# A change to a kernel

A Trainium2 kernel in raw Bass. Each change is traced through the code before it is run; then its result is given, and at the end why.

## The reference

~~~python
import numpy as np
import jax
import jax.numpy as jnp
def _softmax(x, axis=-1):
    return jax.nn.softmax(x, axis=axis)
def _gelu(x):
    return jax.nn.gelu(x, approximate=True)
def _silu(x):
    return jax.nn.silu(x)
def _sigmoid(x):
    return jax.nn.sigmoid(x)
def _layernorm(x, axis=-1, eps=1e-05):
    m = jnp.mean(x, axis=axis, keepdims=True)
    v = jnp.var(x, axis=axis, keepdims=True)
    return (x - m) / jnp.sqrt(v + eps)
def _scatter_add(tgt, idx, src, axis=0):
    return tgt.at[idx].add(src)
def _segment_sum(src, seg, n):
    return jax.ops.segment_sum(src, seg, n)
kernel_name = 'mk_macaron_d1_jaxref_r8_c8e35f'
def setup_inputs(seed: int=0):
    np.random.seed(seed)
    _w = jnp.asarray
    def _L0_attn_setup():
        import jax, jax.numpy as jnp
        import numpy as np
        DIM = 128
        def _circ_conv(x, key):
            D = x.shape[-1]
            return jnp.fft.irfft(jnp.fft.rfft(x, axis=-1) * jnp.fft.rfft(key), n=D, axis=-1)
        def _circ_corr(x, key):
            D = x.shape[-1]
            return jnp.fft.irfft(jnp.fft.rfft(x, axis=-1) * jnp.conj(jnp.fft.rfft(key)), n=D, axis=-1)
        key = jax.random.key(seed)
        k0, k1, k2 = jax.random.split(key, 3)
        B, T, D = (4, 256, DIM)
        x = jax.random.normal(k0, (B, T, D), dtype=jnp.float32)
        bind_key = jax.random.normal(k1, (D,), dtype=jnp.float32) * 0.02
        unbind_key = jax.random.normal(k2, (D,), dtype=jnp.float32) * 0.02
        gate = jnp.ones((1,), dtype=jnp.float32)
        decay = jnp.asarray(0.9, dtype=jnp.float32)
        return {'x': x, 'bind_key': bind_key, 'unbind_key': unbind_key, 'gate': gate, 'decay': decay}
    _L0_attn_in = _L0_attn_setup()
    def _L0_ffn_setup():
        import jax, jax.numpy as jnp
        import numpy as np
        B, T, C, H, E = (1, 32, 128, 256, 8)
        STD = 0.02
        key = jax.random.key(seed)
        ks = jax.random.split(key, 8)
        f32 = jnp.float32
        return {'x': jax.random.normal(ks[0], (B, T, C), f32), 'up': jax.random.normal(ks[1], (E, H, C), f32) * STD, 'gate': jax.random.normal(ks[2], (E, H, C), f32) * STD, 'down': jax.random.normal(ks[3], (E, C, H), f32) * STD, 'router': jax.random.normal(ks[4], (E, C), f32) * STD, 'w_up_s': jax.random.normal(ks[5], (H, C), f32) * STD, 'w_gate_s': jax.random.normal(ks[6], (H, C), f32) * STD, 'w_down_s': jax.random.normal(ks[7], (C, H), f32) * STD}
    _L0_ffn_in = _L0_ffn_setup()
    _d = {'L0_attn_x': _L0_attn_in['x'], 'L0_attn_bind_key': _L0_attn_in['bind_key'], 'L0_attn_unbind_key': _L0_attn_in['unbind_key'], 'L0_attn_gate': _L0_attn_in['gate'], 'L0_attn_decay': _L0_attn_in['decay'], 'L0_ffn_up': _L0_ffn_in['up'], 'L0_ffn_gate': _L0_ffn_in['gate'], 'L0_ffn_down': _L0_ffn_in['down'], 'L0_ffn_router': _L0_ffn_in['router'], 'L0_ffn_w_up_s': _L0_ffn_in['w_up_s'], 'L0_ffn_w_gate_s': _L0_ffn_in['w_gate_s'], 'L0_ffn_w_down_s': _L0_ffn_in['w_down_s']}
    _x0 = _d['L0_attn_x']
    _d['L0_attn_x'] = jax.random.normal(jax.random.fold_in(jax.random.key(seed), 1), (16, 256, 128), dtype=_x0.dtype)
    del _x0
    return _d
def reference(L0_attn_x, L0_attn_bind_key, L0_attn_unbind_key, L0_attn_gate, L0_attn_decay, L0_ffn_up, L0_ffn_gate, L0_ffn_down, L0_ffn_router, L0_ffn_w_up_s, L0_ffn_w_gate_s, L0_ffn_w_down_s):
    def _L0_attn_ref(x, bind_key, unbind_key, gate, decay):
        import jax, jax.numpy as jnp
        import numpy as np
        DIM = 128
        def _circ_conv(x, key):
            D = x.shape[-1]
            return jnp.fft.irfft(jnp.fft.rfft(x, axis=-1) * jnp.fft.rfft(key), n=D, axis=-1)
        def _circ_corr(x, key):
            D = x.shape[-1]
            return jnp.fft.irfft(jnp.fft.rfft(x, axis=-1) * jnp.conj(jnp.fft.rfft(key)), n=D, axis=-1)
        B, T, D = x.shape
        bound = _circ_conv(x, bind_key)
        d = jax.nn.sigmoid(decay)
        pos = jnp.arange(T, dtype=x.dtype)
        diff = pos[:, None] - pos[None, :]
        causal = diff >= 0
        decay_matrix = jnp.where(causal, d ** jnp.maximum(diff, 0.0), 0.0)
        hologram = jnp.einsum('ts,bsd->btd', decay_matrix, bound)
        retrieved = _circ_corr(hologram, unbind_key)
        return x + gate * retrieved
    def _L0_ffn_ref(x, up, gate, down, router, w_up_s, w_gate_s, w_down_s):
        import jax, jax.numpy as jnp
        import numpy as np
        B, T, C, H, E = (1, 32, 128, 256, 8)
        STD = 0.02
        b, t, c = x.shape
        x_ = x.reshape(b * t, c)
        logits = x_ @ router.T
        idx = jnp.argmax(logits, axis=-1)
        onehot = jax.nn.one_hot(idx, router.shape[0], dtype=x.dtype)
        u = jnp.einsum('bc,ehc->ebh', x_, up)
        g = jnp.einsum('bc,ehc->ebh', x_, gate)
        h = jax.nn.silu(g) * u
        ye = jnp.einsum('ebh,ech->ebc', h, down)
        y = jnp.einsum('ebc,be->bc', ye, onehot)
        ys = jax.nn.silu(x_ @ w_gate_s.T) * (x_ @ w_up_s.T) @ w_down_s.T
        return (y + ys).reshape(b, t, c)
    x = L0_attn_x
    x = x + 0.5 * _L0_ffn_ref(_layernorm(x, axis=-1), L0_ffn_up, L0_ffn_gate, L0_ffn_down, L0_ffn_router, L0_ffn_w_up_s, L0_ffn_w_gate_s, L0_ffn_w_down_s)
    x = x + _L0_attn_ref(_layernorm(x, axis=-1), L0_attn_bind_key, L0_attn_unbind_key, L0_attn_gate, L0_attn_decay)
    x = x + 0.5 * _L0_ffn_ref(_layernorm(x, axis=-1), L0_ffn_up, L0_ffn_gate, L0_ffn_down, L0_ffn_router, L0_ffn_w_up_s, L0_ffn_w_gate_s, L0_ffn_w_down_s)
    return x
_drawn_inputs = setup_inputs
def setup_inputs(seed=0):
    import zlib
    import numpy as np
    out = dict(_drawn_inputs(seed))
    spreads = {}
    factors = {'L0_ffn_up': 8.0,
     'L0_ffn_gate': 8.0,
     'L0_ffn_down': 8.0,
     'L0_ffn_router': 8.0,
     'L0_ffn_w_up_s': 8.0,
     'L0_ffn_w_gate_s': 8.0,
     'L0_ffn_w_down_s': 8.0}
    for name, (base, spread) in spreads.items():
        noise = np.random.default_rng([zlib.crc32(name.encode()), seed]).standard_normal(out[name].shape)
        drawn = base * np.exp(spread * noise) if base else spread * noise
        out[name] = jnp.asarray(drawn.astype(out[name].dtype))
    for name, factor in factors.items():
        out[name] = (out[name] * factor).astype(out[name].dtype)
    return out
~~~

## The kernel

This version passes the check below. Parts that the changes do not touch are left out, as marked.

~~~python
from contextlib import ExitStack
import concourse.bass as bass
from concourse import mybir
ALU = mybir.AluOpType
ACT = mybir.ActivationFunctionType
AX = mybir.AxisListType
F32 = mybir.dt.float32
BF16 = mybir.dt.bfloat16
I32 = mybir.dt.int32
P = 128
C = 128
E = 8
SHARED = E
H = 256
HH = H // P
B, T = 16, 256
N = B * T
NT = N // P
TPG = 4
G = NT // TPG
GC = TPG * P
ROW = C + 4
CAP = N + P
X_LOADS = ((0, 1), (1, 2), (2, 4), (4, G))
AHEAD = 3
NB = NT + E - 1
NBL = NB + 1
BU = 8
PAIRS = NBL // 2
LOADS = NBL // BU
WR = 4
AHEAD_UP = 3
AHEAD_DOWN = 2
DUMP = N + E * P
PADS_SP = 5
EPS = 1e-05
DOWN = HH
SHARED_PARTS = [(0, 0)] + [part for g in range(G) for part in ((g, 1), (g + 1, 0), (g, DOWN)) if part[0] < G]
PER_STEP = 2
EARLY = PER_STEP * (G - 1)
LATE = EARLY + 5
ROUTE_STEPS = 7
RSTD_STEPS = 2
LATE_ROWS = 4
SQRT_MAGIC = 0x5F3759DF
NEWTON = 3
NEWTON_STEPS = 2 + 3 * NEWTON + 1
N_CONST = 9
N_TABLE_CONST = 5 + BU
def build(nc, x_in, gu_in, dn_in, router_in, bind_in, unbind_in, gate_in, decay_in, out):
    x_dram = x_in.rearrange("b t c -> (b t) c").rearrange("(i p) c -> p i c", p=P)
    out_dram = out.rearrange("b t c -> (b t) c").rearrange("(i p) c -> p i c", p=P)
    dispatched = nc.dram_tensor("dispatched", [E * CAP, ROW], F32, kind="Internal")
    returned = nc.dram_tensor("returned", [DUMP * (E + 1), C], F32, kind="Internal")
    returned_tiles = returned[0:N, :].rearrange("(i p) c -> p i c", p=P)
    with ExitStack() as ctx:
        def sb(name, shape, dt=F32):
            return ctx.enter_context(nc.sbuf_tensor(name, shape, dt))
        def sem(name):
            return ctx.enter_context(nc.semaphore(name))
        gu = sb("gu", [P, E + 1, 2 * H])
        dn = sb("dn", [P, E + 1, HH, C])
        routerT = sb("routerT", [P, E])
        ident = sb("ident", [P, P])
        before = sb("before", [P, P], BF16)
        ones = sb("ones", [P, P], BF16)
        region = sb("region", [P, E], BF16)
        prefer = sb("prefer", [P, TPG * E])
        pad_base = sb("pad_base", [P, E])
        upto = sb("upto", [P, E, E])
        block_no = sb("block_no", [P, NBL])
        block_dump = sb("block_dump", [P, NBL])
        minus_half = sb("minus_half", [P, TPG])
# ... lines 74 to 79 left out
        decay = sb("decay", [P, 2])
        keep = sb("keep", [P, GC])
        xres = sb("xres", [P, NT, C])
        xn = sb("xn", [P, NT, ROW])
        xa = sb("xa", [P, 2 * TPG, C])
        xnT = sb("xnT", [P, G, GC])
        scanned = sb("scanned", [P, 2, GC])
        st = {k: sb("st_" + k, [P, TPG, 6]) for k in "fa"}
        mv = {k: sb("mv_" + k, [P, NT, 2]) for k in "fa"}
        var = {k: sb("var_" + k, [P, NT]) for k in "fa"}
        minus_mean = {k: sb("minus_mean_" + k, [P, NT]) for k in "fa"}
        scale = {k: sb("scale_" + k, [P, NT]) for k in "fa"}
        shift = {k: sb("shift_" + k, [P, NT]) for k in "fa"}
        scale_more = sb("scale_more", [P, NT])
        guess = sb("guess", [P, LATE_ROWS * TPG], I32)
        step_y = sb("step_y", [P, LATE_ROWS * TPG])
        top = sb("top", [P, TPG])
# ... lines 97 to 128 left out
        ey = sb("ey", [P, NBL, C])
        back = ey
        bank = [ctx.enter_context(nc.psum_tensor(f"bank{i}", [P, GC], F32)) for i in range(8)]
        tp = {"f": bank[0], "a": bank[1]}
# ... lines 133 to 135 left out
        LOG, RANK, TOT = slice(0, TPG * E), slice(TPG * E, 2 * TPG * E), slice(2 * TPG * E, (2 * TPG + 1) * E)
        const_made = sem("const_made")
        table_const = sem("table_const")
        const_chain = sem("const_chain")
        x_in = [sem(f"x_in{i}") for i in range(len(X_LOADS))]
        router_ready, small_in = sem("router_ready"), sem("small_in")
        shared_in, experts_in = sem("shared_in"), sem("experts_in")
# ... lines 143 to 160 left out
        pads_at = sem("pads_at")
        tabs, table_ready = sem("tabs"), sem("table_ready")
        pad_sent = sem("pad_sent")
        back_in = [sem(f"back_in{k}") for k in range(G)]
        x1_done = sem("x1_done")
        scan_done, mixed = sem("scan_done"), sem("mixed")
        selfed, x2_done = sem("selfed"), sem("x2_done")
        blk_in = [sem(f"blk_in{b}") for b in range(NBL)]
        blk_out = sem("blk_out")
        blk_tok = sem("blk_tok")
        blk_turn, blk_xT = sem("blk_turn"), sem("blk_xT")
        blk_wgu = sem("blk_wgu")
        blk_gu, blk_silu, blk_mul = sem("blk_gu"), sem("blk_silu"), sem("blk_mul")
        blk_dn, blk_y = sem("blk_dn"), sem("blk_y")
        x3_done, stored = sem("x3_done"), sem("stored")
        block = ctx.enter_context(nc.Block())
        def tiles(buf, k):
            return buf[:, k * TPG:(k + 1) * TPG, :]
        def cols(buf, k):
            return buf[:, k * TPG:(k + 1) * TPG]
        def tile(buf, i):
            return buf[:, bass.ds(i, 1), :].rearrange("p a c -> p (a c)")
        def by_tile(ap):
            return ap.rearrange("p (t e) -> p t e", t=TPG)
        def valid(k):
            return 0 <= k < G
        def steps(body, ahead):
            for k in range(-ahead, G):
                body(k)
        def parts_at(k, i):
            return SHARED_PARTS[PER_STEP * (k - 1) + i:][:1] if 1 <= k < G else []
        def parts_done(last, down):
            return sum((part == DOWN) == down for g, part in SHARED_PARTS[:last])
        def expert_of(digits, b):
            return digits >> 3 * (b % BU) & E - 1
        def y_of(b):
            return bank[2 + b % 2][:, 0:C]
        def load_digits(eng, i):
            return eng.value_load(tab_exp[0:1, i:i + 1], min_val=0, max_val=E ** BU - 1)
        def send_pads(eng, experts):
            for e in experts:
                row = eng.value_load(pad_row[0:1, e:e + 1], min_val=0, max_val=E * CAP - P)
                eng.dma_start(dispatched[bass.ds(row, P), :], pads[:, e, :]).then_inc(pad_sent, 16)
        def by_newton(kind, n):
            return kind == "f" and G - LATE_ROWS <= n < G
        def rstd_count(kind, n):
            return (n - LATE_ROWS if kind == "f" and n >= G else n) * RSTD_STEPS
        def wait_pos(eng, s, value):
            if value > 0:
                eng.wait_ge(s, value)
        @block.sync
        def _(sp):
            def load_x(i):
                lo, hi = X_LOADS[i]
                sp.dma_start(xres[:, lo * TPG:hi * TPG, :], x_dram[:, lo * TPG:hi * TPG, :]).then_inc(x_in[i], 16)
            load_x(0)
            load_x(1)
            sp.dma_start(routerT[:], router_in).then_inc(router_ready, 16)
            sp.dma_start(gu[:, SHARED, :], gu_in[:, SHARED, :]).then_inc(shared_in, 16)
            sp.dma_start(dn[:, SHARED, :, :], dn_in[:, SHARED, :, :]).then_inc(shared_in, 16)
            load_x(2)
            for key, hank in ((bind_in, hank_b), (unbind_in, hank_u)):
                windows = bass.AP(key.tensor, 0, [[1, P], [1, P]])
                sp.dma_start(hank[:], windows).then_inc(small_in, 16)
            sp.dma_start(gate[:], gate_in.partition_broadcast(P)).then_inc(small_in, 16)
            sp.dma_start(decay[:, 0:1], decay_in.partition_broadcast(P)).then_inc(small_in, 16)
            load_x(3)
            sp.dma_start(gu[:, 0:E, :], gu_in[:, 0:E, :]).then_inc(experts_in, 16)
            sp.dma_start(dn[:, 0:E, :, :], dn_in[:, 0:E, :, :]).then_inc(experts_in, 16)
            def block_row(b):
                return sp.value_load(tab_row[0:1, b:b + 1], min_val=0, max_val=E * CAP - P)
            sp.wait_ge(table_const, N_TABLE_CONST)
            for f in range(2):
                sp.wait_ge(pads_at, f + 1)
                send_pads(sp, range(0, PADS_SP))
                sp.wait_ge(table_ready, f + 1)
                rows = [block_row(b) for b in range(2)]
                sp.wait_ge(pad_sent, 16 * E * (f + 1))
                sp.wait_ge(sent, 16 * NT * (f + 1))
                for b in range(NBL):
                    row = rows[b] if b < 2 else block_row(b)
                    sp.dma_start(xs[:, b, :], dispatched[bass.ds(row, P), :]).then_inc(blk_in[b], 16)
                sp.wait_ge(blk_out, 16 * NB * (f + 1))
                for k in range(G):
                    sp.dma_start(tiles(back, k),
                                 returned_tiles[:, k * TPG:(k + 1) * TPG, :]).then_inc(back_in[k], 16)
            sp.wait_ge(stored, 16 * G)
        @block.gpsimd
        def _(pool):
            chained = [0]
            small = dict(allow_small_or_imprecise_dtypes=True)
            def chain(ins):
                chained[0] += 1
                ins.then_inc(const_chain, 1)
                pool.wait_ge(const_chain, chained[0])
            chain(nc.gpsimd.memset(ident[:], 0.0))
            nc.gpsimd.affine_select(out=ident[:], in_=ident[:], compare_op=ALU.not_equal, fill=1.0, base=0,
                                    pattern=[[-1, P]], channel_multiplier=1).then_inc(const_made, 1)
            nc.gpsimd.memset(minus_half[:], -0.5).then_inc(const_made, 1)
            nc.gpsimd.memset(minus_one[:], -1.0).then_inc(const_made, 1)
            nc.gpsimd.iota(xn[:, :, C:C + 1].bitcast(I32), [[P, NT], [0, 1]], base=0, channel_multiplier=1,
                           **small).then_inc(const_made, 1)
            last_row = pool.to_reg(E * CAP - 1)
            last_back = pool.to_reg(DUMP * (E + 1) - 1)
            def rstd(kind, n, k):
                s = rstd_done[kind]
                pool.wait_ge(stats[kind], n + 1)
                sc = cols(scale[kind], k)
                nc.gpsimd.tensor_tensor(sc, cols(var[kind], k), minus_half[:], ALU.pow).then_inc(s, 1)
                pool.wait_ge(s, rstd_count(kind, n) + 1)
                if kind == "a":
                    nc.gpsimd.tensor_tensor(cols(scale_more, k), sc, minus_one[:], ALU.subtract)
                nc.gpsimd.tensor_tensor(cols(shift[kind], k), sc, cols(minus_mean[kind], k),
                                        ALU.mult).then_inc(s, 1)
            def scatter(f, k):
                pool.wait_ge(slotted, f * G + k + 1)
                for i in range(k * TPG, (k + 1) * TPG):
                    nc.gpsimd.indirect_dma_start(
                        dispatched[:, :], bass.IndirectOffsetOnAxis(slot[:, i:i + 1], 0),
                        xn[:, i, :], None, bounds_check=last_row).then_inc(sent, 16)
            def first_ffn(k):
                if valid(k + AHEAD) and not by_newton("f", k + AHEAD):
                    rstd("f", k + AHEAD, k + AHEAD)
                if valid(k):
                    scatter(0, k)
            def middle(k):
                if valid(k + 4):
                    rstd("a", k + 4, k + 4)
                if valid(k + 2):
                    rstd("f", G + k + 2, k + 2)
                if valid(k):
                    scatter(1, k)
            def experts(f):
                def tokens(pair):
                    pool.wait_ge(blk_turn, f * PAIRS + pair + 1)
                    two = slice(2 * pair, 2 * pair + 2)
                    nc.gpsimd.tensor_tensor(token[:, two], xs[:, two, C].bitcast(I32), to_replica[:, two],
                                            ALU.add).then_inc(blk_tok, 1)
                def send(b):
                    pool.wait_ge(blk_tok, f * PAIRS + b // 2 + 1)
                    pool.wait_ge(blk_y, f * NB + b + 1)
                    nc.gpsimd.indirect_dma_start(
                        returned[:, :], bass.IndirectOffsetOnAxis(token[:, b:b + 1], 0),
                        ey[:, b, :], None, bounds_check=last_back).then_inc(blk_out, 16)
                pool.wait_ge(table_ready, f + 1)
                tokens(0)
                for b in range(NB):
                    if b % 2 == 0 and b + 2 < NBL:
                        tokens(b // 2 + 1)
                    send(b)
            nc.gpsimd.iota(pad_base[:], [[CAP, E]], base=0, channel_multiplier=0, **small).then_inc(table_const, 1)
            nc.gpsimd.iota(block_no[:], [[1, NBL]], base=0, channel_multiplier=0, **small).then_inc(table_const, 1)
            nc.gpsimd.iota(block_dump[:], [[DUMP, NBL]], base=0, channel_multiplier=0,
                           **small).then_inc(table_const, 1)
            for u in range(BU):
                nc.gpsimd.memset(digit[:, u:u + 1], float(E ** u)).then_inc(table_const, 1)
            chain(nc.gpsimd.memset(upto[:], 1.0))
            nc.gpsimd.affine_select(out=upto[:], in_=upto[:], compare_op=ALU.is_ge, fill=0.0, base=0,
                                    pattern=[[1, E], [-1, E]], channel_multiplier=0).then_inc(table_const, 1)
            chain(nc.gpsimd.memset(pads[:], 0.0))
            nc.gpsimd.iota(pads[:, :, C:C + 1].bitcast(I32), [[P, E], [0, 1]], base=N, channel_multiplier=1,
                           **small).then_inc(table_const, 1)
            pool.wait_ge(const_made, 3)
            first_ffn(-AHEAD)
            nc.gpsimd.memset(xn[:, :, C + 1:ROW], 0.0).then_inc(const_made, 1)
            chain(nc.gpsimd.memset(ones[:], 1.0))
            nc.gpsimd.affine_select(out=before[:], in_=ones[:], compare_op=ALU.is_gt, fill=0.0, base=0,
                                    pattern=[[1, P]], channel_multiplier=-1).then_inc(const_made, 1)
            nc.gpsimd.iota(by_tile(prefer[:]), [[0, TPG], [-1, E]], base=E, channel_multiplier=0,
                           **small).then_inc(const_made, 1)
            nc.gpsimd.iota(region[:], [[CAP // P, E]], base=0, channel_multiplier=0, **small).then_inc(const_made, 1)
            nc.gpsimd.memset(chosen[:, 0, TPG, :], 0.0).then_inc(const_made, 1)
            for k in range(1 - AHEAD, 1):
                first_ffn(k)
# ... lines 335 to 340 left out
        def _(act):
            def norm(kind, n, k, dst, at):
                if by_newton(kind, n):
                    act.wait_ge(late_rstd, 1)
                else:
                    act.wait_ge(rstd_done[kind], rstd_count(kind, n) + RSTD_STEPS)
                for t in range(TPG):
                    i = k * TPG + t
                    nc.scalar.activation(dst[:, at * TPG + t, 0:C], xres[:, i, :], ACT.Identity,
                                         bias=shift[kind][:, i:i + 1],
                                         scale=scale[kind][:, i:i + 1]).then_inc(normed[kind], 1)
            def add_self(k):
                act.wait_ge(normed["a"], (k + 1) * TPG)
                for i in range(k * TPG, (k + 1) * TPG):
                    last = nc.scalar.activation(xres[:, i, :], xres[:, i, :], ACT.Identity,
                                                bias=shift["a"][:, i:i + 1], scale=scale_more[:, i:i + 1])
                last.then_inc(selfed, 1)
            def evac_rows(n):
                act.wait_ge(turned["f"], n + 1)
                wait_pos(act, gu_done, (n - G + 1) * HH)
                nc.scalar.activation(xnT[:, n % G, :], tp["f"][:], ACT.Copy).then_inc(xnT_ready, 1)
            def shared(f, g, part):
                if part < HH:
                    silu_half(f * G + g, part)
            def silu_half(n, h):
                act.wait_ge(gu_done, n * HH + h + 1)
                wait_pos(act, mult_done, (n - 1) * HH + h + 1)
                nc.scalar.activation(sg[:, h, :], g_ps[h][:], ACT.Silu).then_inc(silu_done, 1)
            def front(f, k):
# ... lines 370 to 378 left out
                if f == 1 and valid(k + 3):
                    wait_pos(act, turned["a"], k + 2)
                    norm("a", k + 3, k + 3, xa, (k + 3) % 2)
                for g, part in parts_at(k, 1):
                    shared(f, g, part)
                if k == G - 1:
                    act.wait_ge(pads_at, f + 1)
                    send_pads(act, range(PADS_SP, E))
            digits = [None]
            def copy_up(b):
                if b % BU == 0:
                    digits[0] = load_digits(act, b // BU)
                nc.scalar.activation(wgu[:, b % WR, :], tile(gu, expert_of(digits[0], b)),
                                     ACT.Copy).then_inc(blk_wgu, 1)
            def before_experts(f):
                for g, part in SHARED_PARTS[EARLY:LATE - 1]:
                    shared(f, g, part)
                wait_pos(act, blk_gu, f * NB)
                act.wait_ge(experts_in, 16 * 2)
                act.wait_ge(table_ready, f + 1)
                for b in range(AHEAD_UP):
                    copy_up(b)
                shared(f, *SHARED_PARTS[LATE - 1])
            def experts(f):
                def evac_pair(pair):
                    act.wait_ge(blk_turn, f * PAIRS + pair + 1)
                    nc.scalar.activation(xsT[:, pair % 2, :, :],
                                         bank[pair % 2][:, 0:2 * P].rearrange("p (s c) -> p s c", s=2),
                                         ACT.Copy).then_inc(blk_xT, 1)
                def silu(b):
                    act.wait_ge(blk_gu, f * NB + b + 1)
                    nc.scalar.activation(eg[:, b % WR, :], bank[4 + b % WR][:, 0:H], ACT.Silu).then_inc(blk_silu, 1)
                evac_pair(0)
# ... lines 412 to 421 left out
            def first_ffn(k):
                front(0, k)
                if k == 0:
                    act.wait_ge(small_in, 16 * 4)
                    nc.scalar.activation(decay[:, 1:2], decay[:, 0:1], ACT.Tanh, scale=0.5).then_inc(tanh_done, 1)
            nc.scalar.preload_act_table(ACT.Silu)
            steps(first_ffn, 1)
            before_experts(0)
            experts(0)
            for g, part in SHARED_PARTS[LATE:]:
                shared(0, g, part)
            steps(lambda k: front(1, k), 3)
            before_experts(1)
            experts(1)
            for g, part in SHARED_PARTS[LATE:]:
                shared(1, g, part)
            for k in range(G):
                act.wait_ge(x3_done, k + 1)
                act.dma_start(out_dram[:, k * TPG:(k + 1) * TPG, :], tiles(xres, k)).then_inc(stored, 16)
        @block.vector
        def _(dve):
            def stats_of(kind, n, k):
                wait_pos(dve, stats[kind], n)
                for t in range(TPG):
                    moments(kind, k, t)
                aggregate(kind, n, k)
            def moments(kind, k, t):
                nc.vector.bn_stats(st[kind][:, t, :], xres[:, k * TPG + t, :]).then_inc(bn_done[kind], 1)
            def aggregate(kind, n, k):
                done, m = bn_done[kind], tiles(mv[kind], k)
                dve.wait_ge(done, n * (TPG + 1) + TPG)
                for t in range(TPG):
                    last = nc.vector.bn_aggr(m[:, t, :], st[kind][:, t, :])
                last.then_inc(done, 1)
                dve.wait_ge(done, (n + 1) * (TPG + 1))
                nc.vector.tensor_scalar(cols(var[kind], k), m[:, :, 1], EPS, None, ALU.add)
                nc.vector.tensor_scalar(cols(minus_mean[kind], k), m[:, :, 0], -1.0, None,
                                        ALU.mult).then_inc(stats[kind], 1)
            def newton_step(i):
                late = slice((G - LATE_ROWS) * TPG, NT)
                v, y = var["f"][:, late], scale["f"][:, late]
                if i == 0:
                    dve.wait_ge(stats["f"], G)
                    nc.vector.tensor_scalar(guess[:], v.bitcast(I32), 1, None,
                                            ALU.logical_shift_right).then_inc(newton, 1)
                    return
                dve.wait_ge(newton, i)
                if i == 1:
                    nc.vector.tensor_scalar(y.bitcast(I32), guess[:], -1.0, float(SQRT_MAGIC), ALU.mult,
                                            ALU.add).then_inc(newton, 1)
                elif i == NEWTON_STEPS - 1:
                    nc.vector.tensor_tensor(shift["f"][:, late], y, minus_mean["f"][:, late],
# ... lines 474 to 479 left out
                else:
                    nc.vector.scalar_tensor_tensor(out=y, in0=step_y[:], scalar=1.5, in1=y,
                                                   op0=ALU.add, op1=ALU.mult).then_inc(newton, 1)
            def add_half(k, what, done):
                nc.vector.scalar_tensor_tensor(out=tiles(xres, k), in0=what, scalar=0.5, in1=tiles(xres, k),
                                               op0=ALU.mult, op1=ALU.add).then_inc(done, 1)
            def add_back(f, k, done):
                dve.wait_ge(back_in[k], 16 * (f + 1))
                dve.wait_ge(half_done, f * G + k + 1)
                add_half(k, tiles(back, k), done)
            def scan(k):
                dve.wait_ge(turned["a"], k + 1)
                wait_pos(dve, mixed, k - 1)
                nc.vector.tensor_tensor_scan(scanned[:, k % 2, :], keep[:], tp["a"][:], 0.0, ALU.mult,
                                             ALU.add).then_inc(scan_done, 1)
            def add_retrieved(k):
                dve.wait_ge(mixed, k + 1)
                dve.wait_ge(selfed, k + 1)
                nc.vector.tensor_tensor(tiles(xres, k), by_tile(tp["a"][:]), tiles(xres, k),
                                        ALU.add).then_inc(x2_done, 1)
                dve.wait_ge(x2_done, k + 1)
            def shared(f, g, part):
                if part < HH:
                    mult(f * G + g, part)
                else:
                    add_shared(f * G + g, g)
            def mult(n, h):
                dve.wait_ge(silu_done, n * HH + h + 1)
                wait_pos(dve, down_done, n - 1)
                nc.vector.tensor_tensor(hs[:, n % 2, h, :], sg[:, h, :], u_ps[h][:], ALU.mult).then_inc(mult_done, 1)
            def add_shared(n, k):
                dve.wait_ge(down_done, n + 1)
                add_half(k, by_tile(o_ps[:]), half_done)
            def choose(n, q, kind, m, k, root=False):
                step = [0]
                def link(ins):
                    step[0] += 1
                    ins.then_inc(route, 1)
                    if valid(k) and step[0] <= TPG:
                        moments(kind, k, step[0] - 1)
                    if root:
                        newton_step(step[0] - 1)
                    dve.wait_ge(route, n * ROUTE_STEPS + step[0])
# ... lines 523 to 532 left out
                with nc.allow_low_precision("whole numbers up to NT"):
                    nc.vector.tensor_reduce(chosen[:, 1 - q, TPG, :], chosen[:, q, :, :].rearrange("p t e -> p e t"),
                                            AX.X, ALU.add).then_inc(route, 1)
                if valid(k):
                    aggregate(kind, m, k)
            def place_rows(n, k, q):
                dve.wait_ge(ranked, n + 1)
                wait_pos(dve, slotted, n)
                nc.vector.tensor_tensor(place[:], by_tile(rt[:, RANK]), chosen[:, q, 0:TPG, :],
                                        ALU.mult).then_inc(route, 1)
                dve.wait_ge(route, (n + 1) * ROUTE_STEPS)
                with nc.allow_low_precision("whole numbers"):
                    nc.vector.tensor_reduce(cols(slot, k), place[:], AX.X, ALU.add).then_inc(slotted, 1)
            def front(f, k):
                n, q = f * G + k, k % 2
                kind, later = ("f", G - 1 if k == 1 else G) if f == 0 else ("a", k + 4)
                if f == 0 and k == -AHEAD:
                    dve.wait_ge(x_in[0], 16)
                    stats_of("f", 0, 0)
                if f == 0 and k == 1 - AHEAD:
                    dve.wait_ge(x_in[1], 16)
                    stats_of("f", 1, 1)
                if f == 0 and k == 2 - AHEAD:
                    dve.wait_ge(x_in[2], 16)
                    stats_of("f", 2, 2)
                    stats_of("f", 3, 3)
# ... lines 559 to 571 left out
                if f == 0 and k == 0:
                    dve.wait_ge(x_in[3], 16)
                    for late in range(G - LATE_ROWS, G - 1):
                        stats_of("f", late, late)
# ... lines 576 to 579 left out
            def before_experts(f):
                block_experts()
                tables()
                for g, part in SHARED_PARTS[EARLY:LATE - 1]:
                    shared(f, g, part)
                first_weights(f)
                shared(f, *SHARED_PARTS[LATE - 1])
            def add_first(k):
                if valid(k + 4):
                    add_back(0, k + 4, x1_done)
                    dve.wait_ge(x1_done, k + 5)
                    if k < 0:
                        stats_of("a", k + 4, k + 4)
            def middle(k):
                if valid(k + 2):
                    scan(k + 2)
                add_first(k)
                front(1, k)
                if k < -2:
                    shared(0, *SHARED_PARTS[k + 2])
            def pads_behind(f):
                dve.wait_ge(totals, f + 1)
                if f == 0:
                    dve.wait_ge(table_const, N_TABLE_CONST)
                wait_pos(dve, table_ready, f)
                nc.vector.tensor_tensor(pad_row[:], rt[:, TOT], pad_base[:], ALU.add).then_inc(pads_at, 1)
            tab_steps = [0]
            def link(ins):
                tab_steps[0] += 1
                ins.then_inc(tabs, 1)
                dve.wait_ge(tabs, tab_steps[0])
# ... lines 611 to 624 left out
            def tables():
                link(nc.vector.tensor_tensor(past_n[:], past[:], unused[:].unsqueeze(1).to_broadcast([P, NBL, E]),
                                             ALU.mult))
                link(nc.vector.tensor_reduce(blk_from[:], past_n[:], AX.X, ALU.add))
                link(nc.vector.scalar_tensor_tensor(out=to_replica[:], in0=real_blk[:], scalar=float(-DUMP),
                                                    in1=block_dump[:], op0=ALU.mult, op1=ALU.add))
                link(nc.vector.tensor_tensor(packed[:], blk_exp[:].rearrange("p (j s) -> p j s", s=BU),
                                             digit[:].unsqueeze(1).to_broadcast([P, LOADS, BU]), ALU.mult))
                with nc.allow_low_precision("whole numbers below 2 ** 24"):
                    link(nc.vector.tensor_reduce(tab_exp[:], packed[:], AX.X, ALU.add))
                nc.vector.scalar_tensor_tensor(out=tab_row[:], in0=real_blk[:], scalar=float(P), in1=blk_from[:],
                                               op0=ALU.mult, op1=ALU.add).then_inc(table_ready, 1)
            digits = [None]
            def copy_down(b):
                if b % BU == 0:
                    digits[0] = load_digits(dve, b // BU)
                nc.vector.tensor_copy(wdn[:, b % WR, :], tile(dn[:].rearrange("p e h c -> p e (h c)"),
                                                              expert_of(digits[0], b)))
            def first_weights(f):
                wait_pos(dve, blk_dn, f * NB)
                dve.wait_ge(experts_in, 16 * 2)
                dve.wait_ge(table_ready, f + 1)
                for b in range(AHEAD_DOWN):
                    copy_down(b)
            def experts(f):
                def mul(b):
                    dve.wait_ge(blk_silu, f * NB + b + 1)
                    nc.vector.tensor_tensor(eh[:, b % WR, :], eg[:, b % WR, :], bank[4 + b % WR][:, H:2 * H],
                                            ALU.mult).then_inc(blk_mul, 1)
                def evac_y(b):
                    dve.wait_ge(blk_dn, f * NB + b + 1)
                    nc.vector.tensor_copy(ey[:, b, :], y_of(b)).then_inc(blk_y, 1)
                mul(0)
                for b in range(NB):
# ... lines 659 to 665 left out
            def prepare_attention():
                dve.wait_ge(mix_raw, 1)
                nc.vector.tensor_scalar(mix[:], tp["a"][:, 0:C], gate[:], None, ALU.mult).then_inc(setup, 1)
                dve.wait_ge(tanh_done, 1)
                nc.vector.tensor_scalar(decay[:, 0:1], decay[:, 1:2], 0.5, 0.5, ALU.mult, ALU.add).then_inc(setup, 1)
                nc.vector.memset(keep[:], 1.0).then_inc(setup, 1)
                dve.wait_ge(setup, 3)
                nc.vector.tensor_scalar(keep[:], keep[:], decay[:, 0:1], None, ALU.mult).then_inc(setup, 1)
                dve.wait_ge(setup, 4)
                nc.vector.memset(keep[:].rearrange("p (b t) -> p b t", t=T)[:, :, 0], 0.0).then_inc(setup, 1)
                dve.wait_ge(setup, 5)
            def first_ffn(k):
                front(0, k)
                if k == 2:
                    prepare_attention()
# ... lines 681 to 683 left out
            experts(0)
            for g, part in SHARED_PARTS[LATE:-2]:
                shared(0, g, part)
            steps(middle, 4)
            before_experts(1)
            experts(1)
            for g, part in SHARED_PARTS[LATE:-1]:
                shared(1, g, part)
            for k in range(G):
                add_back(1, k, x3_done)
                if k == 2:
                    shared(1, *SHARED_PARTS[-1])
        @block.tensor
        def _(pe):
            def turn(kind, n, src, at, free):
                wait_pos(pe, free, n)
                for t in range(TPG):
                    pe.wait_ge(normed[kind], n * TPG + t + 1)
                    last = nc.tensor.transpose(tp[kind][:, t * P:(t + 1) * P], src[:, at * TPG + t, 0:C], ident[:])
                last.then_inc(turned[kind], 1)
            def shared(f, g, part):
                n = f * G + g
                if part < HH:
                    gate_up(n, g, part)
                else:
                    down(n)
            def gate_up(n, g, h):
                pe.wait_ge(xnT_ready, n + 1)
                wait_pos(pe, mult_done, (n - 1) * HH + h + 1)
                for ps, at in ((g_ps[h], h * P), (u_ps[h], H + h * P)):
                    last = nc.tensor.matmul(ps[:], gu[:, SHARED, at:at + P], xnT[:, g, :], start=True, stop=True)
                last.then_inc(gu_done, 1)
            def down(n):
                pe.wait_ge(mult_done, (n + 1) * HH)
                wait_pos(pe, half_done, n)
                for t in range(TPG):
                    for h in range(HH):
                        last = nc.tensor.matmul(o_ps[:, t * C:(t + 1) * C], hs[:, n % 2, h, t * P:(t + 1) * P],
                                                dn[:, SHARED, h, :], start=(h == 0), stop=(h == HH - 1))
                last.then_inc(down_done, 1)
            def front(f, k):
                n, q = f * G + k, k % 2
                if n == 1:
                    pe.wait_ge(shared_in, 16 * 2)
                for g, part in parts_at(k, 0):
                    shared(f, g, part)
                if valid(k):
                    if n == 0:
                        pe.wait_ge(router_ready, 16)
                        pe.wait_ge(const_made, N_CONST)
                    pe.wait_ge(xnT_ready, n + 1)
                    wait_pos(pe, route, n * ROUTE_STEPS)
                    for t in range(TPG):
                        last = nc.tensor.matmul(rt[:, t * E:(t + 1) * E], xnT[:, k, t * P:(t + 1) * P], routerT[:],
                                                start=True, stop=True)
                    last.then_inc(logits, 1)
                if f == 1 and valid(k + 2):
                    pe.wait_ge(scan_done, k + 3)
                    for t in range(TPG):
                        last = nc.tensor.matmul(tp["a"][:, t * C:(t + 1) * C], scanned[:, q, t * P:(t + 1) * P],
                                                mix[:], start=True, stop=True)
                    last.then_inc(mixed, 1)
                for g, part in parts_at(k, 1):
                    shared(f, g, part)
                if valid(k + 1):
                    turn("f", n + 1, xn, k + 1, xnT_ready)
                if valid(k):
                    pe.wait_ge(route, n * ROUTE_STEPS + ROUTE_STEPS - 1)
                    if k == G - 1:
                        count_all()
                    ranks = by_tile(rt[:, RANK])
                    nc.tensor.matmul(ranks, before[:], chosen[:, q, 0:TPG, :], start=True, stop=False)
                    for t in range(TPG - 1):
                        nc.tensor.matmul(ranks[:, t + 1:TPG, :], ones[:],
                                         chosen[:, q, t:t + 1, :].to_broadcast([P, TPG - 1 - t, E]),
                                         start=False, stop=False)
                    nc.tensor.matmul(ranks, ones[:], chosen[:, q, TPG:TPG + 1, :].to_broadcast([P, TPG, E]),
                                     start=False, stop=False)
                    nc.tensor.matmul(ranks, ones[:], region[:].unsqueeze(1).to_broadcast([P, TPG, E]),
                                     start=False, stop=True).then_inc(ranked, 1)
                if f == 1 and valid(k + 3):
                    turn("a", k + 3, xa, 1 - q, x2_done)
            def count_all():
                nc.tensor.matmul(rt[:, TOT], ones[:], chosen[:, G % 2, TPG, :], start=True,
                                 stop=True).then_inc(totals, 1)
            def experts(f):
                def turn_pair(pair):
                    for t in range(2):
                        pe.wait_ge(blk_in[2 * pair + t], (f + 1) * 16)
                        last = nc.tensor.transpose(bank[pair % 2][:, t * P:(t + 1) * P], xs[:, 2 * pair + t, 0:C],
                                                   ident[:])
                    last.then_inc(blk_turn, 1)
                def gate_up_block(b):
                    if b % 2 == 0:
                        pe.wait_ge(blk_xT, f * PAIRS + b // 2 + 1)
                    if b % 2 or b < AHEAD_UP:
                        pe.wait_ge(blk_wgu, f * NB + b + 1)
                    for i in range(2 * HH):
                        last = nc.tensor.matmul(bank[4 + b % WR][:, i * P:(i + 1) * P],
                                                wgu[:, b % WR, i * P:(i + 1) * P], xsT[:, b // 2 % 2, b % 2, :],
                                                start=True, stop=True)
                    last.then_inc(blk_gu, 1)
                def down_block(b):
                    pe.wait_ge(blk_mul, f * NB + b + 1)
                    for h in range(HH):
                        last = nc.tensor.matmul(y_of(b), eh[:, b % WR, h * P:(h + 1) * P],
                                                wdn[:, b % WR, h * C:(h + 1) * C],
                                                start=(h == 0), stop=(h == HH - 1))
                    last.then_inc(blk_dn, 1)
                pe.wait_ge(table_ready, f + 1)
                turn_pair(0)
                pe.wait_ge(half_done, f * G + parts_done(LATE, down=True))
                pe.wait_ge(mult_done, f * G * HH + parts_done(LATE, down=False))
                gate_up_block(0)
                for b in range(NB):
# ... lines 799 to 808 left out
            def first_ffn(k):
                front(0, k)
                if k == 1:
                    pe.wait_ge(small_in, 16 * 4)
                    nc.tensor.matmul(tp["a"][:, 0:C], hank_u[:], hank_b[:], start=True, stop=True).then_inc(mix_raw, 1)
            pe.wait_ge(const_made, 1)
            steps(first_ffn, 1)
            for g, part in SHARED_PARTS[EARLY:LATE]:
# ... lines 817 to 828 left out
def kernel(L0_attn_x, L0_attn_bind_key, L0_attn_unbind_key, L0_attn_gate, L0_attn_decay, L0_ffn_up, L0_ffn_gate,
# ... lines 830 to 833 left out
    def a(x):
        return np.asarray(x)
# ... lines 836 to 852 left out
    ins = [nc.dram_tensor("in_" + name, v.shape, mybir.dt.from_np(v.dtype), kind="ExternalInput").ap()
           for name, v in arrays.items()]
    out = nc.dram_tensor("out", (B, T, C), F32, kind="ExternalOutput").ap()
# ... lines 856 to 859 left out
~~~

## The check

Each version is built for the chip and then run in the instruction-level simulator with its race detector on. The run must end, and the outputs must be finite and agree with the reference within bounds. A version can fail by a data race, a semaphore race, a deadlock, NaN or inf, wrong values, a read of memory that it has not written, or a refusal by the build. The simulator fills memory that was never written with NaN and refuses most reads of bytes that still belong to an earlier tile.

## Change 1, to the kernel above

~~~diff
--- before.py
+++ after.py
@@ -48,11 +48,12 @@
 N_CONST = 9
 N_TABLE_CONST = 5 + BU
 def build(nc, x_in, gu_in, dn_in, router_in, bind_in, unbind_in, gate_in, decay_in, out):
-    x_dram = x_in.rearrange("b t c -> (b t) c").rearrange("(i p) c -> p i c", p=P)
-    out_dram = out.rearrange("b t c -> (b t) c").rearrange("(i p) c -> p i c", p=P)
+    def by_four(rows):
+        return rows.rearrange("(k p t) c -> p k (t c)", p=P, t=TPG)
+    x_dram, out_dram = (by_four(v.rearrange("b t c -> (b t) c")) for v in (x_in, out))
     dispatched = nc.dram_tensor("dispatched", [E * CAP, ROW], F32, kind="Internal")
-    returned = nc.dram_tensor("returned", [DUMP * (E + 1), C], F32, kind="Internal")
-    returned_tiles = returned[0:N, :].rearrange("(i p) c -> p i c", p=P)
+    returned = nc.dram_tensor("returned", [N, C], F32, kind="Internal")
+    returned_dram = by_four(returned[0:N, :])
     with ExitStack() as ctx:
         def sb(name, shape, dt=F32):
             return ctx.enter_context(nc.sbuf_tensor(name, shape, dt))
@@ -176,12 +177,16 @@
         block = ctx.enter_context(nc.Block())
         def tiles(buf, k):
             return buf[:, k * TPG:(k + 1) * TPG, :]
+        def groups(buf, lo, hi):
+            return buf[:, lo * TPG:hi * TPG, :].rearrange("p (k t) c -> p k (t c)", t=TPG)
         def cols(buf, k):
             return buf[:, k * TPG:(k + 1) * TPG]
         def tile(buf, i):
             return buf[:, bass.ds(i, 1), :].rearrange("p a c -> p (a c)")
         def by_tile(ap):
             return ap.rearrange("p (t e) -> p t e", t=TPG)
+        def by_row(ap):
+            return ap.rearrange("p (j t) -> p j t", t=TPG)
         def valid(k):
             return 0 <= k < G
         def steps(body, ahead):
@@ -212,7 +217,7 @@
         def _(sp):
             def load_x(i):
                 lo, hi = X_LOADS[i]
-                sp.dma_start(xres[:, lo * TPG:hi * TPG, :], x_dram[:, lo * TPG:hi * TPG, :]).then_inc(x_in[i], 16)
+                sp.dma_start(groups(xres, lo, hi), x_dram[:, lo:hi, :]).then_inc(x_in[i], 16)
             load_x(0)
             load_x(1)
             sp.dma_start(routerT[:], router_in).then_inc(router_ready, 16)
@@ -242,8 +247,7 @@
                     sp.dma_start(xs[:, b, :], dispatched[bass.ds(row, P), :]).then_inc(blk_in[b], 16)
                 sp.wait_ge(blk_out, 16 * NB * (f + 1))
                 for k in range(G):
-                    sp.dma_start(tiles(back, k),
-                                 returned_tiles[:, k * TPG:(k + 1) * TPG, :]).then_inc(back_in[k], 16)
+                    sp.dma_start(groups(back, k, k + 1), returned_dram[:, k:k + 1, :]).then_inc(back_in[k], 16)
             sp.wait_ge(stored, 16 * G)
         @block.gpsimd
         def _(pool):
@@ -258,10 +262,10 @@
                                     pattern=[[-1, P]], channel_multiplier=1).then_inc(const_made, 1)
             nc.gpsimd.memset(minus_half[:], -0.5).then_inc(const_made, 1)
             nc.gpsimd.memset(minus_one[:], -1.0).then_inc(const_made, 1)
-            nc.gpsimd.iota(xn[:, :, C:C + 1].bitcast(I32), [[P, NT], [0, 1]], base=0, channel_multiplier=1,
-                           **small).then_inc(const_made, 1)
+            nc.gpsimd.iota(xn[:, :, C].bitcast(I32).rearrange("p (k t) -> p k t", t=TPG), [[GC, G], [1, TPG]], base=0,
+                           channel_multiplier=TPG, **small).then_inc(const_made, 1)
             last_row = pool.to_reg(E * CAP - 1)
-            last_back = pool.to_reg(DUMP * (E + 1) - 1)
+            last_back = pool.to_reg(N - 1)
             def rstd(kind, n, k):
                 s = rstd_done[kind]
                 pool.wait_ge(stats[kind], n + 1)
@@ -301,7 +305,7 @@
                     pool.wait_ge(blk_y, f * NB + b + 1)
                     nc.gpsimd.indirect_dma_start(
                         returned[:, :], bass.IndirectOffsetOnAxis(token[:, b:b + 1], 0),
-                        ey[:, b, :], None, bounds_check=last_back).then_inc(blk_out, 16)
+                        ey[:, b, :], None, bounds_check=last_back, oob_is_err=False).then_inc(blk_out, 16)
                 pool.wait_ge(table_ready, f + 1)
                 tokens(0)
                 for b in range(NB):
@@ -437,7 +441,7 @@
                 shared(1, g, part)
             for k in range(G):
                 act.wait_ge(x3_done, k + 1)
-                act.dma_start(out_dram[:, k * TPG:(k + 1) * TPG, :], tiles(xres, k)).then_inc(stored, 16)
+                act.dma_start(out_dram[:, k:k + 1, :], groups(xres, k, k + 1)).then_inc(stored, 16)
         @block.vector
         def _(dve):
             def stats_of(kind, n, k):
@@ -699,7 +703,8 @@
                 wait_pos(pe, free, n)
                 for t in range(TPG):
                     pe.wait_ge(normed[kind], n * TPG + t + 1)
-                    last = nc.tensor.transpose(tp[kind][:, t * P:(t + 1) * P], src[:, at * TPG + t, 0:C], ident[:])
+                    to = by_row(tp["a"][:])[:, :, t] if kind == "a" else tp["f"][:, t * P:(t + 1) * P]
+                    last = nc.tensor.transpose(to, src[:, at * TPG + t, 0:C], ident[:])
                 last.then_inc(turned[kind], 1)
             def shared(f, g, part):
                 n = f * G + g
@@ -740,7 +745,7 @@
                 if f == 1 and valid(k + 2):
                     pe.wait_ge(scan_done, k + 3)
                     for t in range(TPG):
-                        last = nc.tensor.matmul(tp["a"][:, t * C:(t + 1) * C], scanned[:, q, t * P:(t + 1) * P],
+                        last = nc.tensor.matmul(tp["a"][:, t * C:(t + 1) * C], by_row(scanned[:, q, :])[:, :, t],
                                                 mix[:], start=True, stop=True)
                     last.then_inc(mixed, 1)
                 for g, part in parts_at(k, 1):
~~~

### Trace

1. The hunks in order.
 - DRAM views: `x_dram`, `out_dram` and `returned_dram` become `[P, G, 512]` through `by_four`, and `returned` shrinks from `[DUMP * (E + 1), C]` to `[N, C]`.
 - Helpers: `groups` views SBUF tiles as `p k (t c)`; `by_row` views 512 columns as `p j t`.
 - `load_x`: target `groups(xres, lo, hi)`, source `x_dram[:, lo:hi, :]`, semaphore `x_in[i]`.
 - Loads of `back`: `groups(back, k, k + 1)` and `back_in[k]`.
 - `iota` of token numbers in `xn[:, :, C]`, with `const_made`; `last_back` becomes `N - 1`.
 - Indirect send to `returned`: adds `oob_is_err=False`, with `blk_out`.
 - Store: `out_dram[:, k:k + 1, :]`, with `stored`.
 - `turn("a")`: transposes write bank 1 with a column step of 4.
 - Mixing matmul: stationary operand is `scanned` with a step of 4.

2. Row map. `"(k p t) c -> p k (t c)"` with p=128, t=4 and N=4096 gives k=8=G. Row 512k+4p+t goes to partition p, group k, tile t. In DRAM, t steps 128 elements and c steps 1, so `(t c)` is one run of 512. In SBUF `xres` is `[P, 32, 128]`, so the four tiles of a group are also one run of 512. Load 0 moves `[128,1,512]` to `[128,1,512]`; load 2 (2 to 4) moves `[128,2,512]` on both sides; load 3 (4 to 8) moves `[128,4,512]`. Together the four loads cover tiles 0 to 31 once. Partitions stay in dim 0, as the Trainium skill's DMA page requires of an SBUF side.

3. Is a name used after rebinding? `x_in` later becomes a semaphore list, but the generator is unpacked on its own line, before `x_in = [sem(...)]`. `v` is then still the input AP. Closed.

4. Do the load and statistics waits still cover the bytes? `stats_of("f", 0, 0)` waits `x_in[0]` and reads tiles 0 to 3, which load 0 writes. Groups 2 and 3 wait for `x_in[2]`, whose load writes tiles 8 to 15. The late statistics begin at group 4 after `x_in[3]`, which covers tiles 16 to 31. Normalisation is per row, so the new order of rows does not alter its result.

5. Token numbers. The new `iota` computes 512k + t + 4p. Examples: tile 0, p=0 gives 0; tile 1, p=0 gives 1; tile 14 (k=3, t=2), p=5 gives 1536+2+20=1558; tile 31, p=127 gives 3584+3+508=4095. These equal the row map of step 2. The output is `[P, 32]` with a step of ROW elements, split to `[P, 8, 4]`, and the pattern counts are 8 and 4. The 4-byte bitcast keeps the element size, and `xs[:, two, C].bitcast(I32)` is the same kind of strided view. It still increments `const_made` once, so the three counts, 1, 3 and `N_CONST`=9, stand. `norm` writes only `0:C`, so the number survives to the second FFN.

6. Could routing need the old row order? Ranks count chosen rows over partitions (`before`) and tiles (`ones`), which gives each row a distinct slot in any order. The stored token travels with the row. The logits use `xnT[:, k, t * P:(t + 1) * P]`, and the "f" transpose keeps tile t in columns 128t onward, so logits, the shared FFN's `o_ps` columns and `xres` tiles still agree on (t, p). No dependence found.

7. The smaller `returned`: which tokens reach the send? Real rows carry 0 to 4095. Pads carry N + 128e + p, from 4096 to 5119, and DUMP = 4096+1024 = 5120. `to_replica` is `-DUMP * real_blk + DUMP * b`, that is DUMP·(b−real_blk). How `real_blk` is formed is in the omitted part of `block_experts`. The old allocation had E+1=9 replicas: 32 full blocks leave at most 8 surplus entries of NBL=40, consistent with b−real_blk from 0 to 8. A surplus block with difference 1 sends to at least 5120; a pad in a real block sends to at least 4096. Both exceed `last_back`=4095. A real row in a real block sends below 4096 and is kept.

8. Does dropping break anything? With `oob_is_err=False` out-of-range rows are to be skipped and not reported. Each real token is kept once, so all 4096 rows of `returned` are written before the load. Former pad destinations were never read: the old view took `returned[0:N, :]`. Duplicates among kept indices: the DMA page warns of repeated destination rows, and real tokens are distinct. A surplus block, even if it copies a real block's rows, lies above the bound.

9. Does a send with every row dropped still count? `sp.wait_ge(blk_out, 16 * NB * (f + 1))` needs 39·16=624, then 1248. The skill's semaphore section says all 16 engines of a software-generated DMA post the +1 whatever the transfer shape; it does not treat rows dropped by a bound. The increment is attached to the DMA, not to each row. This is the remaining dependence on builder or simulator behaviour, with no printed line that contradicts it.

10. Loading `back`. `back = ey` is `[P, 40, 128]`; k=0 takes tiles 0 to 3 and k=7 takes tiles 28 to 31, inside 40. The loads follow the `blk_out` wait, after the sends have read `ey` and filled `returned`. Row 512k+4p+t lands at partition p, tile 4k+t, and `add_back` adds `tiles(back, k)` to the matching `xres` tiles. The second round's sends follow `table_ready` 2, which DVE reaches after its first round of `add_back`, each behind `back_in[k]`.

11. Time order for the scan. Group k holds rows 512k to 512k+511, two batches of T=256. `turn("a")` writes tile t to `by_row(tp["a"][:])[:, :, t]`, columns 4j+t for j=0..127. Column 0 is row 0; t=1, j=64 gives column 257, row 257; t=3, j=127 gives column 511. Columns are consecutive times, and `keep` is zero at columns 0 and 256, exactly the batch starts. `scan` reads the whole bank contiguously, as the recurrence needs.

12. Is that PSUM output legal? It is fp32, 128 elements, span 3+4·127=511, inside one 2 KiB bank. The Trainium skill's PSUM page puts displaced writes on transposes of 1- or 2-byte elements; for 4-byte ones it names slowness from non-contiguous patterns. The interleaved writes hit disjoint columns, and clearing written bits for one transpose leaves data of the others intact. DVE waits `turned["a"]`, incremented on the fourth transpose; matmuls complete in order.

13. Mixing. `by_row(scanned[:, q, :])[:, :, t]` is `[128, 128]`, columns 4j+t. With it as stationary operand, output partition j is row 4j+t, placed in columns t·C. For t=2, j=5 this is local row 22, the same as `xres` partition 5, tile 2. `by_tile(tp["a"][:])` in `add_retrieved` therefore matches. PE waits `scan_done` k+3 before overwriting bank 1 and reading `scanned`. For k=−2 it is 1, q=0, and scan(0) wrote slot 0; for k=5 it is 8, q=1, and scan(7) wrote slot 1. The operand is fp32 in SBUF with a single free step of 4, expressible as a step/count pair.

14. Bank 1's next writer. `turn("a", k+3, ...)` waits `x2_done` through `free`, after `add_retrieved` has read the bank. The changed step does not leave the bank, so those waits cover the same region. The earlier `mix_raw` use of `tp["a"][:, 0:C]` is separate and unchanged.

15. Store. `out_dram[:, k:k + 1, :]` uses the same map as the load, with `x3_done` k+1 before it; eight stores give `stored` 128 = 16·G. All adds in `xres` kept the (p, tile) position, so output rows return to their origin.

16. Weighing. Load, token numbers, return, scan order, mixing and store all carry the map 512k+4p+t consistently, with no semaphore count altered. The riskiest new access is the bounded send into `returned`; `last_back = pool.to_reg(N - 1)` with `oob_is_err=False` closes it, since pads start at N. What remains is a small risk over the omitted `real_blk` lines and the counting of dropped rows. The forecast is that the version passes.

Verdict before the run: it passes the check (chance of passing: 90 in 100).

### Result

The version passed the check. It also gave the right result on a Trainium2 chip.

## Why change 1 passed

A near version produced NaN or inf:

~~~text
NonfiniteError: returned has 65536 nan elements, 100%
~~~

From that version to this one (the hunks that bear on the fault; 8 others are left out):

~~~diff
--- before.py
+++ after.py
@@ -243,6 +248,5 @@
                 sp.wait_ge(blk_out, 16 * NB * (f + 1))
                 for k in range(G):
-                    sp.dma_start(tiles(back, k),
-                                 returned_tiles[:, k * TPG:(k + 1) * TPG, :]).then_inc(back_in[k], 16)
+                    sp.dma_start(groups(back, k, k + 1), returned_dram[:, k:k + 1, :]).then_inc(back_in[k], 16)
             sp.wait_ge(stored, 16 * G)
         @block.gpsimd
@@ -302,5 +306,5 @@
                     nc.gpsimd.indirect_dma_start(
                         returned[:, :], bass.IndirectOffsetOnAxis(token[:, b:b + 1], 0),
-                        ey[:, b, :], None, bounds_check=last_back, compute_op=ALU.add).then_inc(blk_out, 16)
+                        ey[:, b, :], None, bounds_check=last_back, oob_is_err=False).then_inc(blk_out, 16)
                 pool.wait_ge(table_ready, f + 1)
                 tokens(0)
~~~

The returned rows are where this could break most easily. Nothing printed fills `returned` except the indirect send, so each send must itself define the rows it touches. The passing send is a plain write. Real tokens are 0 to 4095 and unique; pads start at N = 4096 and surplus blocks at DUMP = 5120. `bounds_check=last_back, oob_is_err=False`, with `last_back` at N - 1, therefore drops only rows that nobody reads, and all 4096 rows are written before `sp.wait_ge(blk_out, 16 * NB * (f + 1))` lets the load start.

The near version sent with `compute_op=ALU.add`. An accumulating DMA reads its destination, by the Trainium skill's DMA page. `returned` was never written, the check fills such memory with NaN, and NaN plus a value stays NaN. The message counts 65536 elements, 100%: this is 128 · 4 · 128, one load of `tiles(back, k)`, likely the first. The other printed change, in the load of `back`, moves addresses and defines no starting value; eight hunks are not shown here.

The deciding rule joins the skill page (accumulate reads the destination) and the check's NaN fill. On a chip the add would start from whatever the memory holds, and in the second pass from the first pass's results, since no printed line clears `returned`; not run.

The trace in hindsight. The forecast was right. Step 8 decided it: each real token is kept once, so every row of `returned` is written before the load, and step 10 places the load behind that wait. Step 7 rested partly on the left-out forming of `real_blk`, and said so; its range of 0 to 8 recounts as 39 − 31 with 32 real blocks. The passes in the simulator and on the chip settle step 9's doubt for this input: sends with dropped rows did not keep `blk_out` from its counts of 624 and 1248. They also settle that the fp32 transpose with a column step of 4 was accepted and gave right values.

To carry over. When a change touches an indirect DMA into an internal DRAM tensor, check whether it writes or accumulates: an accumulate needs every destination row that is later read defined beforehand, and a plain bounded write needs every row later read to be among those kept or to be written by something else.
